# A change to a kernel

A Trainium2 kernel in raw Bass. Each change is traced through the code before it is run; then its result is given, and at the end why.

## The inputs

From the reference program:

~~~python
kernel_name = 'mk_vit_tower_d1_tok_img768_r4_afa6cb'
~~~

The reference program's inputs, by name, type and shape:

~~~text
x: float32 [8, 3, 128, 128]
L0_tok_ln_gamma: float32 [3840]
L0_tok_ln_beta: float32 [3840]
L0_tok_w: float32 [3840, 192]
L0_tok_b: float32 [192]
L0_attn_qkv_w: float32 [576, 192]
L0_attn_qkv_b: float32 [576]
L0_attn_out_w: float32 [192, 192]
L0_attn_out_b: float32 [192]
L0_ffn_router_w: float32 [8, 192]
L0_ffn_w1: float32 [8, 192, 768]
L0_ffn_b1: float32 [8, 768]
L0_ffn_w2: float32 [8, 768, 192]
L0_ffn_b2: float32 [8, 192]
~~~

## The kernel

This version passes the check below. Parts that the changes do not touch are left out, as marked.

~~~python
from contextlib import ExitStack
import concourse.bass as bass
from concourse import mybir
F32 = mybir.dt.float32
F32R = mybir.dt.float32r
U32 = mybir.dt.uint32
ALU = mybir.AluOpType
ACT = mybir.ActivationFunctionType
AX_X = mybir.AxisListType.X
P = 128
PATCH = 16
LN_EPS = 1e-5
HEADS = 12
STRIDE = 8
NEG = -1e30
def vit_tower(nc, x, tok_gamma, tok_beta, tok_w, tok_b, qkv_w, qkv_b, out_w, out_b,
              router_w, w1, b1, w2, b2, out):
    B, C, IMG, _ = x.shape
    D = tok_w.shape[1]
    E, _, F = w1.shape
    GRID = IMG // PATCH
    S = GRID * GRID
    T = B * S
    TT = T // P
    HD = D // HEADS
    NK = S // STRIDE
    SHIFTS = 5
    FEAT = SHIFTS * C * PATCH * PATCH
    QR = PATCH // 2
    REM = D - P
    FC = F // P
# ... lines 32 to 34 left out
    HALO = 112
# ... lines 36 to 40 left out
    with ExitStack() as ctx:
        def sb(name, shape, dt=F32):
            return ctx.enter_context(nc.sbuf_tensor(name, shape, dt))
        def sem(name):
            return ctx.enter_context(nc.semaphore(name))
        ps = ctx.enter_context(nc.psum_tensor("ps", [P, 8, 512], F32))
# ... lines 47 to 50 left out
        ident = band[:, BAND0:BAND0 + P]
# ... lines 52 to 57 left out
        group = sb("group", [P, 16])
        group8 = sb("group8", [P, 8])
        tri = sb("tri", [P, NK, 8])
# ... lines 61 to 67 stand in the diff
        iota_e = sb("iota_e", [P, E])
        early = sb("early", [P, C * QR * IMG + 2 * GRID * HALO])
        img = early[:, 0:C * QR * IMG].rearrange("p (c q w) -> p c q w", c=C, q=QR)
# ... lines 71 to 83 left out
        sq = sb("sq", [P, 3, 2, T])
        halo = sb("halo", [P, 4 * T])
        x_halo = halo[:, 0:2 * T].rearrange("p (k t) -> p k t", k=2)
        sq_halo = halo[:, 2 * T:].rearrange("p (k t) -> p k t", k=2)
        W1H, W1L, W1R, W2S = 0, F, 2 * F, 3 * F
        wsplit = [sb(f"wsplit{i}", [P, 3 * F + FC * 2 * D], F32R) for i in range(2)]
# ... lines 90 to 106 left out
        raw = sb("raw", [P, 9 * 2 * P])
        wraw = raw[0:WROWS, :].rearrange("p (n d) -> p n d", n=9)
# ... lines 109 to 115 stand in the diff
        bn = sb("bn", [P, 2, TT, 6])
        mv = sb("mv", [P, 2, TT, 2])
# ... lines 118 to 124 left out
        G, TG = 2, 2 * P
        vv = shifted[:, 0:TT * 2 * D].rearrange("p (t s n) -> p t s n", t=TT, s=2)
        qk_prod = shifted[:, TT * 2 * D:TT * 2 * D + G * 4 * TG].rearrange("p (g s k t) -> p g s k t", g=G, s=2, k=2)
        vbd = shifted[:, TT * 5 * D:TT * 5 * D + B * D].rearrange("p (b n) -> p b n", b=B)
        part_sum = [a.rearrange("p (r t n) -> p r t n", r=2, t=2) for a in (halo[:, 4 * D:8 * D], raw[:, 8 * D:12 * D])]
        PROWS = HEADS * (NK + 2)
# ... lines 131 to 137 stand in the diff
        pr = sb("pr", [P, TT, HEADS, NS])
        mx = sb("mx", [P, TT, HEADS])
        den = sb("den", [P, TT, HEADS])
        rden = sb("rden", [P, TT, HEADS])
# ... lines 142 to 144 left out
        acc = h2
        n2t = big_r[:, 4 * T:8 * T].rearrange("p (k t) -> p k t", k=4)
        g_hi = big_r[:, 8 * T:12 * T].rearrange("p (k t) -> p k t", k=4)
        g_lo = big_r[:, 12 * T:16 * T].rearrange("p (k t) -> p k t", k=4)
        NG = 4
        gf = early[:, STAGE:STAGE + NG * T].rearrange("p (k t) -> p k t", k=NG)
        lg = sb("lg", [P, TT, E])
        top = sb("top", [P, TT, 8])
        topi = sb("topi", [P, TT, 8], U32)
        topf = sb("topf", [P, TT, 8])
# ... lines 155 to 161 stand in the diff
        d_img = [sem(f"d_img{c}") for c in range(C)]
        d_wsh = [[sem(f"d_wsh{half}_{s}") for s in range(SHIFTS)] for half in range(2)]
        d_stage = [sem("d_stage0"), sem("d_stage1")]
        s_first_cols = sem("s_first_cols")
        d_prev = [sem(f"d_prev{t}") for t in range(TT)]
        c_edge, c_pick, c_halo0, c_gath0, c_pool, c_band, c_shiftm, c_ones, c_mask, c_euler = (
            sem(n) for n in ("c_edge", "c_pick", "c_halo0", "c_gath0", "c_pool", "c_band", "c_shiftm", "c_ones",
# ... lines 169 to 175 left out
        s_wdup, s_watps, s_wathi, s_watlo = (sem(n) for n in ("s_wdup", "s_watps", "s_wathi", "s_watlo"))
        s_beta, s_bias, s_emb, s_sumsq, s_meansq = (sem(n) for n in ("s_beta", "s_bias", "s_emb", "s_sumsq", "s_meansq"))
        s_first, s_betapart, s_sqpart = (sem(n) for n in ("s_first", "s_betapart", "s_sqpart"))
        s_stat, s_pow, s_u, s_urow = (sem(n) for n in ("s_stat", "s_pow", "s_u", "s_urow"))
        s_t1, s_t2, s_h = (sem(n) for n in ("s_t1", "s_t2", "s_h"))
        s_bn, s_mv, s_ve, s_rs, s_n, s_ndup = (sem(n) for n in ("s_bn", "s_mv", "s_ve", "s_rs", "s_n", "s_ndup"))
# ... lines 182 to 189 stand in the diff
            sem(n) for n in ("s_vbias", "s_row", "s_at", "s_ahi", "s_alo", "s_op", "s_h2"))
# ... lines 191 to 197 stand in the diff
        s_evl, s_acc, s_dve = (sem(n) for n in ("s_evl", "s_acc", "s_dve"))
        block = ctx.enter_context(nc.Block())
        XB = [1, 2, 3, 4, 5, 6]
# ... lines 201 to 213 stand in the diff
        OFF = [0, 1, -1, PATCH, -PATCH]
        def pieces(first, last):
            cut = first + (last - first) // 16 * 16
            return [(first, cut)] + [(cut, last)] * (cut < last)
# ... lines 218 to 245 left out
        def split_low_w2(pool, e, slot):
            st, ws = staged[slot], wsplit[slot]
            pool.wait_ge(s_w1lo, e + 1)
            pool.wait_ge(s_w2hi, e * 2 + 2)
            w2v = ws[:, W2S:].rearrange("p (c n) -> p c n", c=FC)
            nc.gpsimd.tensor_tensor(w2v[:, :, 0:D], st[:, 2 * F:].rearrange("p (c n) -> p c n", c=FC),
                                    w2v[:, :, D:].bitcast(F32), ALU.subtract).then_inc(s_w2lo, 1)
        def copy(o, a):
            return nc.scalar.activation(o, a, ACT.Copy)
        def split_high(slot, part):
            st, ws = staged[slot], wsplit[slot]
            if part < 2:
                to = (W1H, W1R)[part]
                copy(ws[:, to:to + F], st[:, part * F:(part + 1) * F]).then_inc(s_w1hi, 1)
            else:
                c = slice((part - 2) * FC // 2, (part - 1) * FC // 2)
                copy(ws[:, W2S:].rearrange("p (c n) -> p c n", c=FC)[:, c, D:],
                     st[:, 2 * F:].rearrange("p (c n) -> p c n", c=FC)[:, c]).then_inc(s_w2hi, 1)
        def small_dmas(sp):
# ... lines 265 to 269 left out
            sp.dma_start(b1raw[:], b1.rearrange("e (c p) -> (e c) p", p=P)).then_inc(d_small, 16)
            sp.dma_start(qkvb_row[:], every(qkv_b)).then_inc(d_rows, 16)
            sp.dma_start(outb_row[:], every(out_b)).then_inc(d_rows, 16)
            for n, (o, m) in enumerate(((0, P), (P, REM), (D, P), (D + P, REM))):
                sp.dma_start(bqk[0:m, n:n + 1], qkv_b[o:o + m].unsqueeze(1),
                             allow_slow_non_contiguous=True).then_inc(d_bqk, 16)
# ... lines 276 to 283 stand in the diff
            for n, (a, b) in enumerate(order):
                lhs, rhs = (x_of(a), w_of(b)) if x_stationary else (w_of(b), x_of(a))
                mm = nc.tensor.matmul(dst, lhs, rhs, start=(first and n == 0), stop=(last and n == 4))
            return mm
# ... lines 288 to 299 left out
        def _(sp):
# ... lines 301 to 305 left out
            for half in range(2):
                for s in range(SHIFTS):
                    lo = half * P + OFF[s]
                    first, last = max(0, lo), min(2 * P, lo + P)
# ... lines 310 to 315 left out
            for c in range(C):
# ... lines 317 to 320 left out
                sp.dma_start(w_halo[64 + PATCH * c:64 + PATCH * (c + 1)], above_below).then_inc(d_halo_w, 16)
            sp.dma_start(tokb_row[:], tok_b.unsqueeze(0)).then_inc(d_tokb, 16)
            small_dmas(sp)
            sp.wait_ge(s_xt, XGROUPS)
# ... lines 325 to 330 stand in the diff
                for a, z in pieces(1, P):
                    sp.dma_start(vv[a:z, t, 1], vv[a - 1:z - 1, t, 0]).then_inc(d_prev[t], 16)
            with sp.Fori(1, E // 2) as i:
                for slot in range(2):
                    sp.wait_ge(s_w1lo, i * 2 + slot - 1)
                    sp.wait_ge(s_w2lo, i * 2 + slot - 1)
# ... lines 337 to 343 left out
        def _(pool):
            nc.gpsimd.memset(gb_nat[:, :, 2, :], 1.0).then_inc(c_ones, 1)
            step = [0]
            def then(ins):
                step[0] += 1
                ins.then_inc(c_pool, 1)
                pool.wait_ge(c_pool, step[0])
            then(nc.gpsimd.memset(band[:], 0.0))
            then(nc.gpsimd.affine_select(out=band[:], in_=band[:], compare_op=ALU.not_equal, fill=1.0,
                                         base=BAND0, pattern=[[-1, 432]], channel_multiplier=1))
# ... lines 354 to 361 left out
            for pick, base, per in ((pick_left, PICK0 * PATCH, PATCH),
                                    (pick_right, PICK0 * PATCH - (PATCH - 1), PATCH),
                                    (pick_last, PICK0 - (P - PATCH), 1)):
                nc.gpsimd.affine_select(out=pick, in_=pick, compare_op=ALU.not_equal, fill=1.0, base=base,
                                        pattern=[[-per, PICKW]], channel_multiplier=1).then_inc(c_pick, 1)
# ... lines 367 to 369 left out
            nc.gpsimd.memset(ones_f[:], 1.0).then_inc(c_ones, 1)
            nc.gpsimd.memset(euler[:], 2.718281828459045).then_inc(c_euler, 1)
# ... lines 372 to 385 stand in the diff
                                         channel_multiplier=1))
            then(nc.gpsimd.memset(group[:], 1.0))
            then(nc.gpsimd.affine_select(out=group[:], in_=group[:], compare_op=ALU.is_ge, fill=0.0,
                                         base=0, pattern=[[-8, 16]], channel_multiplier=1))
            then(nc.gpsimd.affine_select(out=group[:], in_=group[:], compare_op=ALU.is_ge, fill=0.0,
                                         base=7, pattern=[[8, 16]], channel_multiplier=-1))
            then(nc.gpsimd.tensor_tensor(group8[:], group[:, 0:8], group[:, 8:16], ALU.add))
            then(nc.gpsimd.memset(tri[:], 0.0))
            then(nc.gpsimd.affine_select(out=tri[:], in_=tri[:], compare_op=ALU.is_ge, fill=NEG,
                                         base=0, pattern=[[-1, NK], [1, 8]], channel_multiplier=0))
# ... lines 396 to 398 left out
            then(nc.gpsimd.affine_select(out=near[:], in_=near[:], compare_op=ALU.not_equal, fill=NEG,
                                         base=0, pattern=[[-1, 2], [-8, 16]], channel_multiplier=1))
            then(nc.gpsimd.affine_select(out=near[:, 1], in_=near[:, 1], compare_op=ALU.not_equal, fill=NEG,
                                         base=0, pattern=[[-S, 16]], channel_multiplier=1))
            for e in range(E):
                nc.gpsimd.memset(iota_e[:, e:e + 1], float(e)).then_inc(c_mask, 1)
            pool.wait_ge(s_wlo, 3)
            pool.wait_ge(s_beta, 1)
# ... lines 407 to 413 stand in the diff
                                        neg_half[:, 0:2], ALU.pow).then_inc(s_rs, 1)
            pool.wait_ge(c_ones, 3)
            for g in range(G):
                ts = slice(2 * g, 2 * g + 2)
                pool.wait_ge(s_stat, g + 1)
                nc.gpsimd.tensor_tensor(st4[:, 5, ts], st4[:, 4, ts], neg_half[:, ts], ALU.pow).then_inc(s_pow, 1)
# ... lines 420 to 425 stand in the diff
                for s in range(2):
                    nc.gpsimd.tensor_tensor(part_sum[g][:, s].rearrange("p t (g d) -> p t g d", d=HD),
                                            vv[:, ts, s].rearrange("p t (g d) -> p t g d", d=HD),
                                            pr[:, ts, :, NK + s].unsqueeze(3).broadcast_to([P, 2, HEADS, HD]),
                                            ALU.mult).then_inc(s_nvp, 1)
# ... lines 431 to 450 left out
        def _(act):
# ... lines 452 to 457 left out
            for g in range(XGROUPS):
# ... lines 459 to 461 left out
                for out_t, s_done in ((xh, s_xhi), (sq, s_xsq)):
                    if out_t is xh:
                        dst = xh[:, c:2 * C:C, :]
                    else:
                        dst = sq[:, c]
                    dst = dst.rearrange("p k (b y w) -> p k b y w", b=B, w=GRID)[:, :, :, :, 4 * wh:4 * wh + 4]
                    nc.scalar.activation(dst, src, ACT.Copy if out_t is xh else ACT.Square).then_inc(s_done, 1)
            for k in range(2):
                for wh in range(2):
                    act.wait_ge(s_ht, 2 * k + wh + 1)
                    src = ps[:, HB[2 * k + wh], :].rearrange("p (w y h b) -> p h b y w", w=4, b=B, h=2)
                    dst = x_halo[:, k].rearrange("p (b y w) -> p b y w", b=B, y=GRID)[:, :, :, 4 * wh:4 * wh + 4]
# ... lines 474 to 487 left out
            def small_high(n):
                rem, _, _, col = WGROUPS[n]
# ... lines 490 to 522 left out
            def transposed_q(g):
                cols = slice(g * TG, (g + 1) * TG)
                act.wait_ge(s_qt, g + 1)
                nc.scalar.activation(qt[:, 0, cols], ps[:, QB[g], 0:TG], ACT.Identity,
                                     bias=bqk[:, 0:1]).then_inc(s_qtsb, 1)
                nc.scalar.activation(qt[0:REM, 1, cols], ps[0:REM, QB[g], TG:2 * TG], ACT.Identity,
# ... lines 529 to 535 stand in the diff
                                     scale=float(HD) ** -0.5).then_inc(s_exp, 1)
            def transposed_p(g):
                act.wait_ge(s_ptps, g + 1)
                copy(ptsb[:, g * TG:(g + 1) * TG], ps[0:PROWS, PTB[g], 0:TG]).then_inc(s_pt, 1)
            def last_columns_again(which, g, dst):
                for t in (2 * g, 2 * g + 1):
                    act.wait_ge(s_n, which * TT + t + 1)
                    copy(dst[:, t, D:], dst[:, t, P:D]).then_inc(s_ndup, 1)
            last_columns_again(0, 0, n1)
            high_parts(0, s_nt, NTB, nt, s_nhi)
            act.wait_ge(d_bqk, 16 * BQK_DMAS)
# ... lines 547 to 570 stand in the diff
                last_columns_again(1, g, n2)
                high_parts(g, s_n2t, N2B, n2t, s_n2hi)
            def pair(i, last, first=False):
                for j in range(2 * FC):
                    k, f, slot = i * (2 * FC) + j, j % FC, j // FC
# ... lines 576 to 591 left out
        def _(pe):
# ... lines 593 to 598 left out
            dst = ps[:, 0, 0:2 * (SHIFTS - 1) * 9].rearrange("p (h s k) -> p s h k", h=2, s=SHIFTS - 1)
# ... lines 600 to 747 left out
            def nx(cols):
                return lambda a: nt[:, a, cols]
            def wx_(cols):
                return lambda b: wat[:, b, cols]
            def transposed_q(g):
                cols = slice(g * TG, (g + 1) * TG)
                triple(ps[:, QB[g], 0:TG], nx(cols), wx_(slice(0, P)), False)
                triple(ps[0:REM, QB[g], TG:2 * TG], nx(cols), wx_(slice(P, D)), False).then_inc(s_qt, 1)
            def transposed_k(g):
                cols = slice(g * TG, (g + 1) * TG)
                triple(ps[:, KB[g], 0:TG], nx(cols), wx_(slice(D, D + P)), False)
# ... lines 759 to 783 stand in the diff
            def scores_of(g):
                return ps[:, SB[g], 0:2 * HEADS * NS].rearrange("p (t g s) -> p t g s", t=2, s=NS)
            def strided_scores(g):
                pe.wait_ge(s_qtsb, 2 * g + 2)
                pe.wait_ge(s_kbd, 2 * g + 2)
                for n, (m, kbd, heads) in enumerate(((P, kbd_a, slice(0, 8)), (REM, kbd_b, slice(8, HEADS)))):
                    for b in range(4 * g, 4 * g + 4):
# ... lines 791 to 806 stand in the diff
                    mm = nc.tensor.transpose(ps[0:PROWS, PTB[g], n * P:(n + 1) * P],
                                             pr[:, 2 * g + n].rearrange("p g s -> p (g s)"), ident)
                mm.then_inc(s_ptps, 1)
            def strided_values(g):
                pe.wait_ge(s_vbd, 2 * g + 2)
                pe.wait_ge(s_pt, g + 1)
                for b in range(4 * g, 4 * g + 4):
                    n = b // 2 % 2
                    mm = nc.tensor.matmul(ps[b % 2 * S:(b % 2 + 1) * S, PVB[g], n * D:(n + 1) * D],
                                          ptsb[:, b * S:(b + 1) * S], vbd[0:PROWS, b], start=True, stop=True)
                mm.then_inc(s_pv, 1)
# ... lines 818 to 821 left out
            def projection(g):
                pe.wait_ge(s_ahi, g + 1)
                pe.wait_ge(s_alo, g + 1)
                for n in range(2):
                    tok = slice((2 * g + n) * P, (2 * g + n + 1) * P)
# ... lines 827 to 836 stand in the diff
                                      wat[:, part, OUT0:OUT0 + D].bitcast(F32), start=(n == 0), stop=(n == 2))
            mm.then_inc(s_vbias, 1)
            pe.wait_ge(s_t2, 2)
            pe.wait_ge(s_nhi, 1)
# ... lines 841 to 881 stand in the diff
                c0 = (j % FC) * P
                if j % FC == 0:
                    pe.wait_ge(s_w1m, i * 2 + j // FC + 1)
                    pe.wait_ge(s_w1lo, i * 2 + j // FC + 1)
                triple(ps[:, HPB[j % 4], :], lambda a: n2t[:, a, :],
                       lambda b: ws[:, offs[b] + c0:offs[b] + c0 + P], False).then_inc(s_mm1, 1)
            def layer2(i, j):
                f, slot = j % FC, j // FC
                w2c = wsplit[slot][:, W2S + f * 2 * D:W2S + (f + 1) * 2 * D]
# ... lines 891 to 893 left out
                for t in range(TT):
                    tok = slice(t * P, (t + 1) * P)
# ... lines 896 to 904 left out
            for g in range(G):
# ... lines 906 to 910 left out
                for j in range(EARLY):
                    if (g, j) == (0, 1):
                        transposes(1, n2, s_n, lambda t: TT + t + 1, N2B, s_n2t, s_ndup)
                    mm = triple(ps[:, HPB[j], cols], lambda a: n2t[:, a, cols],
                                lambda b: wsplit[0][:, offs[b] + j * P:offs[b] + (j + 1) * P], False)
                    if g == 1:
# ... lines 917 to 947 stand in the diff
        @block.vector
        def _(dve):
            def tt(o, a, b, op):
                return nc.vector.tensor_tensor(o, a, b, op)
# ... lines 952 to 995 left out
            for half in range(2):
                for s in range(SHIFTS):
                    dve.wait_ge(d_wsh[half][s], loads_of(half, s))
                    for c in range(C):
# ... lines 1000 to 1004 left out
                        else:
                            dve.wait_ge(s_merge, half * C * SHIFTS + (s - 1) * C + c + 1)
                            ins = nc.vector.scalar_tensor_tensor(out=dst, in0=src, scalar=gam, in1=dst,
# ... lines 1008 to 1079 left out
            def normalised(which, g, src, dst):
                dve.wait_ge(s_rs, which * G + g + 1)
                for t in (2 * g, 2 * g + 1):
                    nc.vector.tensor_scalar(dst[:, t, 0:D], src[:, t], mv[:, which, t, 0:1],
                                            rs[:, which, t:t + 1], ALU.subtract, ALU.mult).then_inc(s_n, 1)
            def low_parts(g, hi_ready, banks, dst, done):
                dve.wait_ge(hi_ready, g + 1)
# ... lines 1087 to 1092 stand in the diff
            dve.wait_ge(s_bias, 1)
            embedding(0)
# ... lines 1095 to 1099 left out
            low_parts(0, s_nhi, NTB, nt, s_nlo)
            embedding(1)
            statistics(0, 1, h, s_h, lambda t: t + 1)
# ... lines 1103 to 1119 stand in the diff
                for n, m in enumerate((P, REM)):
                    for s in range(2):
                        nc.vector.scalar_tensor_tensor(
                            out=qk_prod[0:m, g, s, n, s:TG], in0=ps[0:m, KB[g], n * TG:(n + 1) * TG - s],
                            scalar=bqk[0:m, 2 + n:3 + n], in1=qt[0:m, n, g * TG + s:(g + 1) * TG],
                            op0=ALU.add, op1=ALU.mult).then_inc(s_prod, 1)
# ... lines 1126 to 1144 left out
            def outputs(g):
                ts = slice(2 * g, 2 * g + 2)
                acc_g = part_sum[g]
                dve.wait_ge(s_pv, g + 1)
                dve.wait_ge(s_nv, g + 1)
                tt(acc_g[:, 1], acc_g[:, 0], ps[:, PVB[g], 0:2 * D].rearrange("p (t n) -> p t n", t=2),
                   ALU.add).then_inc(s_pvn, 1)
                dve.wait_ge(s_pvn, g + 1)
                dve.wait_ge(s_rden, g + 1)
# ... lines 1154 to 1172 stand in the diff
            def residual(g):
                dve.wait_ge(s_op, g + 1)
                ts = slice(2 * g, 2 * g + 2)
                tt(h2[:, ts], h[:, ts], ps[:, OB[g], 0:2 * D].rearrange("p (t n) -> p t n", t=2),
                   ALU.add).then_inc(s_h2, 1)
# ... lines 1178 to 1182 left out
            low_parts(0, s_n2hi, N2B, n2t, s_n2lo)
            normalised(1, 1, h2, n2)
# ... lines 1185 to 1191 stand in the diff
                    nc.vector.max(top[:, t], lg[:, t]).then_inc(s_gtop, 1)
                dve.wait_ge(s_gtop, TT)
                tt(gs[:, 0], top[:, :, 1], top[:, :, 0], ALU.subtract).then_inc(s_gsub, 1)
            def their_experts():
                for t in range(TT):
                    nc.vector.max_index(topi[:, t], top[:, t], lg[:, t]).then_inc(s_gidx, 1)
# ... lines 1198 to 1202 left out
            def gate_values():
                dve.wait_ge(s_gexp, 1)
                link(nc.vector.tensor_scalar(gs[:, 0], gs[:, 1], 1.0, None, ALU.add))
                link(nc.vector.reciprocal(gs[:, 2], gs[:, 0]))
                link(tt(gs[:, 3], gs[:, 1], gs[:, 2], ALU.mult))
                for n in range(2):
# ... lines 1209 to 1228 stand in the diff
                                                       op0=ALU.mult, op1=ALU.add).then_inc(s_evl, 1)
                    for t in (t0, t0 + 1):
                        dve.wait_ge(s_evl, e * TT + t + 1)
                        nc.vector.scalar_tensor_tensor(out=acc[:, t], in0=ps[:, AB[t], D:2 * D],
                                                       scalar=gates[:, t, bass.ds(e, 1)], in1=t_a[:, t],
                                                       op0=ALU.mult, op1=ALU.add).then_inc(s_acc, 1)
            def pair(i, last, first=False):
                for slot in range(2):
# ... lines 1237 to 1248 stand in the diff
            low_hidden(0, 0)
            low_hidden(0, 1)
# ... lines 1251 to 1275 left out
~~~

## The check

Each version is built for the chip and then run in the instruction-level simulator with its race detector on. The run must end, and the outputs must be finite and agree with the reference within bounds. A version can fail by a data race, a semaphore race, a deadlock, NaN or inf, wrong values, a read of memory that it has not written, or a refusal by the build. The simulator fills memory that was never written with NaN and refuses most reads of bytes that still belong to an earlier tile. The race detector takes semaphore waits and drains, with what follows from them, as order. Queue order serves between TensorE's matmuls and transposes, except in the row-tile case below; on another engine it does not order a compute instruction's write after an earlier compute instruction's read, whatever the distance. It also counts as data races, when nothing orders them, two engines on one PSUM bank and 32-partition quadrant, reads included; two matmuls from different row tiles of one tiling mode into one bank and quadrant; and two Pool instructions in which different Q7 cores both read or both write the same 16 partitions, the cores being counted from each operand's start partition. A wait on an engine's compute instruction covers its earlier compute instructions. Most reads of SBUF or PSUM bytes last written under another tensor's name are refused, padding included.

## Change 1, to the kernel above

~~~diff
--- before.py
+++ after.py
@@ -61,7 +61,8 @@
         tri_p = sb("tri_p", [P, NK, 8])
         near = sb("near", [P, 2, 16])
         mask = sb("mask", [P, NK + 2])
-        head_of_row = sb("head_of_row", [P, 8])
+        head_of_row = sb("head_of_row", [P, 32])
+        place = sb("place", [P, HEADS, NK + 2])
         head_of_key = sb("head_of_key", [P, HEADS])
         sel = sb("sel", [P, 2, HEADS, NK + 2])
         mask_x = sb("mask_x", [P, 2, HEADS, NK + 2])
@@ -109,7 +110,6 @@
         wat = sb("wat", [P, 3, SPAN], F32R)
         b1raw = sb("b1raw", [E * FC, P])
         b1t = sb("b1t", [P, E * FC])
-        b2sb = sb("b2sb", [E, D])
         bqk = sb("bqk", [P, 4])
         bias_v = sb("bias_v", [P, 2])
         const_row = sb("const_row", [P, D])
@@ -131,7 +131,9 @@
         ptsb = halo[0:PROWS, 3 * T:4 * T]
         qt = sq[:, 0, :, :]
         kbd_a = sq[:, 1, 1, :].rearrange("p (i g k) -> p i g k", i=G, g=8)
+        near_t = sq[:, 1, 0, :].rearrange("p (g t) -> p g t", g=G)
         sq_part = sq[:, 2, 1, :]
+        b2_rows = sq[:, 0:2].rearrange("p a b t -> p (a b t)")[:, 0:E * D]
         kbd_b = sq[:, 2, 0, 0:B * 4 * NK].rearrange("p (i g k) -> p i g k", i=G, g=4)
         NS = NK + 2
         sc = sb("sc", [P, TT, HEADS, NS])
@@ -155,7 +157,6 @@
         oh = sb("oh", [P, 2, TT, E])
         gs = sb("gs", [P, 4, TT])
         gates = sb("gates", [P, TT, E])
-        gt = halo[0:E, 0:T].rearrange("e (t p) -> e t p", t=TT)
         lgt = halo[0:E, T:2 * T]
         d_gb, d_halo_w, d_tokb, d_rows, d_small, d_bqk, d_out = (
             sem(n) for n in ("d_gb", "d_halo_w", "d_tokb", "d_rows", "d_small", "d_bqk", "d_out"))
@@ -182,8 +183,8 @@
         s_nt, s_nhi, s_nlo = (sem(n) for n in ("s_nt", "s_nhi", "s_nlo"))
         s_qt, s_qtsb, s_kt, s_kbd = (sem(n) for n in ("s_qt", "s_qtsb", "s_kt", "s_kbd"))
         s_vps, s_vbd, s_tok, s_vtok = (sem(n) for n in ("s_vps", "s_vbd", "s_tok", "s_vtok"))
-        s_mask, s_maskx, s_prod, s_sps, s_mx, s_sub, s_exp, s_rden = (
-            sem(n) for n in ("s_mask", "s_maskx", "s_prod", "s_sps", "s_mx", "s_sub", "s_exp", "s_rden"))
+        s_mask, s_maskx, s_prod, s_nearps, s_nearsb, s_sps, s_mx, s_sub, s_exp, s_rden = (
+            sem(n) for n in ("s_mask", "s_maskx", "s_prod", "s_nearps", "s_nearsb", "s_sps", "s_mx", "s_sub", "s_exp", "s_rden"))
         s_ptps, s_pt, s_pv, s_nvp, s_nv, s_pvn, s_ao, s_aodup = (
             sem(n) for n in ("s_ptps", "s_pt", "s_pv", "s_nvp", "s_nv", "s_pvn", "s_ao", "s_aodup"))
         s_vbias, s_row, s_at, s_ahi, s_alo, s_op, s_h2 = (
@@ -191,7 +192,7 @@
         s_n2t, s_n2hi, s_n2lo = (sem(n) for n in ("s_n2t", "s_n2hi", "s_n2lo"))
         s_rl, s_rlsb, s_rt, s_gsub, s_gexp, s_gtop, s_gidx, s_gate = (
             sem(n) for n in ("s_rl", "s_rlsb", "s_rt", "s_gsub", "s_gexp", "s_gtop", "s_gidx", "s_gate"))
-        s_gtps, s_gt, s_b2, s_b2add = (sem(n) for n in ("s_gtps", "s_gt", "s_b2", "s_b2add"))
+        d_b2, s_b2add = (sem(n) for n in ("d_b2", "s_b2add"))
         s_mm1, s_gelu, s_ghi, s_glo, s_mm2 = (sem(n) for n in ("s_mm1", "s_gelu", "s_ghi", "s_glo", "s_mm2"))
         s_w1hi, s_w2hi, s_w1m, s_w1lo, s_w2lo = (
             sem(n) for n in ("s_w1hi", "s_w2hi", "s_w1m", "s_w1lo", "s_w2lo"))
@@ -201,13 +202,12 @@
         HB = [1, 2, 3, 4]
         WB = [5, 6, 7, 5]
         EMB0, SQB, UB, BETAB = 1, 6, 0, 7
-        NTB, QB, KB, VB, VRB, SB = (6, 5), (2, 4), (1, 3), (0, 7, 0, 7), (2, 1, 4, 3), (6, 5)
-        PTB, PVB, ATB, OB, N2B = (6, 5), (0, 7), (2, 1), (6, 5), (4, 3)
-        RB, VBB = 6, 7
-        EARLY = 2
+        NTB, QB, KB, VB, VRB, NB, SB = (6, 5), (2, 4), (1, 3), (6, 5), (1, 6, 3, 5), (2, 4), (0, 7)
+        PTB, PVB, ATB, OB, N2B = (2, 4), (0, 7), (1, 6), (2, 4), (3, 5)
+        RB, VBB, RTB = 7, 5, 6
+        EARLY = 3
         LAG = 3
         HPB = [0, 1, 2, 3]
-        GTB = HPB[(2 * FC - LAG - 1) % 4]
         AB = [4, 5, 6, 7]
         WGROUPS = [(0, 0, 4, 0), (1, 0, 4, 0), (0, 4, 4, 384), (1, 4, 4, 384)]
         XGROUPS = 2 * C
@@ -276,8 +276,7 @@
             for rows, n, o in ((slice(0, P), 0, 2 * D), (slice(0, REM), 1, 2 * D + P), (slice(REM, P), 1, 2 * D + P)):
                 sp.dma_start(bias_v[rows, n:n + 1], qkv_b[o:o + rows.stop - rows.start].unsqueeze(1),
                              allow_slow_non_contiguous=True).then_inc(d_bqk, 16)
-            sp.dma_start(b2sb[:], b2).then_inc(d_bqk, 16)
-        SMALL_DMAS, BQK_DMAS = 4, 8
+        SMALL_DMAS, BQK_DMAS = 4, 7
         def triple(dst, x_of, w_of, x_stationary, first=True, last=True):
             order = ((0, 0), (0, 1), (1, 0), (2, 2), (3, 2)) if x_stationary else \
                 ((0, 0), (1, 0), (0, 1), (2, 2), (3, 2))
@@ -325,6 +324,8 @@
             load_expert(sp, 0, 0)
             sp.wait_ge(s_ht, 4)
             load_expert(sp, 1, 1)
+            sp.wait_ge(s_sps, G)
+            sp.dma_start(b2_rows, b2.rearrange("e d -> (e d)").unsqueeze(0).broadcast_to([P, E * D])).then_inc(d_b2, 16)
             sp.wait_ge(s_first_cols, 2)
             for t in range(TT):
                 sp.wait_ge(s_vtok, t + 1)
@@ -372,14 +373,20 @@
             nc.gpsimd.memset(neg_half[:], -0.5).then_inc(c_ones, 1)
             then(nc.gpsimd.memset(head_of_row[:], 1.0))
             then(nc.gpsimd.affine_select(out=head_of_row[:], in_=head_of_row[:], compare_op=ALU.is_ge, fill=0.0,
-                                         base=0, pattern=[[-HD, 8]], channel_multiplier=1))
+                                         base=0, pattern=[[-HD, 32]], channel_multiplier=1))
             then(nc.gpsimd.affine_select(out=head_of_row[:], in_=head_of_row[:], compare_op=ALU.is_ge, fill=0.0,
-                                         base=HD - 1, pattern=[[HD, 8]], channel_multiplier=-1))
+                                         base=HD - 1, pattern=[[HD, 32]], channel_multiplier=-1))
             then(nc.gpsimd.memset(head_of_key[:], 1.0))
             then(nc.gpsimd.affine_select(out=head_of_key[:], in_=head_of_key[:], compare_op=ALU.is_ge, fill=0.0,
                                          base=0, pattern=[[-(NK + 2), HEADS]], channel_multiplier=1))
             then(nc.gpsimd.affine_select(out=head_of_key[:], in_=head_of_key[:], compare_op=ALU.is_ge, fill=0.0,
                                          base=NK + 1, pattern=[[NK + 2, HEADS]], channel_multiplier=-1))
+            then(nc.gpsimd.memset(place[:], 0.0))
+            for q in range(4):
+                heads = slice(q // 2 * 8, min(HEADS, q // 2 * 8 + 8))
+                to = place[:, heads, NK + q % 2]
+                then(nc.gpsimd.affine_select(out=to, in_=to, compare_op=ALU.not_equal, fill=1.0, base=-32 * q,
+                                             pattern=[[-1, heads.stop - heads.start]], channel_multiplier=1))
             then(nc.gpsimd.memset(sel[:], 0.0))
             then(nc.gpsimd.affine_select(out=sel[:, :, :, 0:NK], in_=sel[:, :, :, 0:NK], compare_op=ALU.not_equal, fill=1.0,
                                          base=0, pattern=[[-S, 2], [0, HEADS], [-STRIDE, NK]],
@@ -407,7 +414,6 @@
             nc.gpsimd.memset(vv[0:1, :, 1], 0.0).then_inc(s_first_cols, 1)
             nc.gpsimd.memset(qk_prod[:, :, 1, :, 0:1], 0.0).then_inc(s_first_cols, 1)
             split_low_w1(pool, 0, 0)
-            split_low_w2(pool, 0, 0)
             def rstd(which, g):
                 pool.wait_ge(s_ve, which * G + g + 1)
                 nc.gpsimd.tensor_tensor(rs[:, which, 2 * g:2 * g + 2], ve[:, which, 2 * g:2 * g + 2],
@@ -420,6 +426,8 @@
                 if g == 0:
                     rstd(0, 0)
             rstd(0, 1)
+            pool.wait_ge(s_nlo, 1)
+            split_low_w2(pool, 0, 0)
             def near_values(g):
                 ts = slice(2 * g, 2 * g + 2)
                 pool.wait_ge(s_exp, g + 1)
@@ -529,7 +537,10 @@
                                      bias=bqk[0:REM, 1:2]).then_inc(s_qtsb, 1)
             def values(t):
                 act.wait_ge(s_tok, t + 1)
-                copy(vv[:, t, 0], ps[:, VB[t], 0:D]).then_inc(s_vtok, 1)
+                copy(vv[:, t, 0], ps[:, VB[t // 2], t % 2 * D:(t % 2 + 1) * D]).then_inc(s_vtok, 1)
+            def near_rows(g):
+                act.wait_ge(s_nearps, g + 1)
+                copy(near_t[:, g], ps[:, NB[g], 0:TG]).then_inc(s_nearsb, 1)
             def exponentials(g):
                 act.wait_ge(s_sub, g + 1)
                 nc.scalar.activation(pr[:, 2 * g:2 * g + 2], sc[:, 2 * g:2 * g + 2], ACT.Exp,
@@ -547,24 +558,26 @@
             transposed_q(0)
             last_columns_again(0, 1, n1)
             values(0)
+            values(1)
             high_parts(1, s_nt, NTB, nt, s_nhi)
-            values(1)
+            near_rows(0)
+            transposed_q(1)
+            exponentials(0)
+            near_rows(1)
+            transposed_p(0)
+            values(2)
+            values(3)
+            exponentials(1)
+            transposed_p(1)
             act.wait_ge(s_emb, G + 1)
             act.wait_ge(d_stage[1], 16 * STAGE_DMAS)
             split_high(1, 0)
-            transposed_q(1)
-            values(2)
-            exponentials(0)
-            values(3)
-            transposed_p(0)
-            exponentials(1)
-            transposed_p(1)
-            split_high(1, 1)
             for g in range(G):
                 act.wait_ge(s_ao, g + 1)
                 copy(ao[:, 2 * g:2 * g + 2, D:], ao[:, 2 * g:2 * g + 2, P:D]).then_inc(s_aodup, 1)
                 high_parts(g, s_at, ATB, aot, s_ahi)
             nc.scalar.activation(table_in[:], neg_half[:, 0:1], ACT.Gelu)
+            split_high(1, 1)
             split_high(1, 2)
             split_high(1, 3)
             for g in range(G):
@@ -759,25 +772,15 @@
                 triple(ps[0:REM, KB[g], TG:2 * TG], nx(cols), wx_(slice(D + P, 2 * D)), False).then_inc(s_kt, 1)
             def values(t):
                 own = slice(t * P, (t + 1) * P)
-                if t >= 2:
-                    pe.wait_ge(s_vtok, t - 1)
-                triple(ps[:, VB[t], 0:D], nx(own), wx_(slice(2 * D, 3 * D)), True).then_inc(s_tok, 1)
+                triple(ps[:, VB[t // 2], t % 2 * D:(t % 2 + 1) * D], nx(own), wx_(slice(2 * D, 3 * D)), True).then_inc(s_tok, 1)
             def repeated_v(t):
-                pe.wait_ge(s_vtok, t + 1)
-                if t == 0:
-                    pe.wait_ge(s_qtsb, 2)
-                elif t == 1:
-                    pe.wait_ge(s_prod, 4)
-                elif t == 2:
-                    pe.wait_ge(s_qtsb, 4)
-                else:
-                    pe.wait_ge(s_prod, 8)
+                pe.wait_ge(s_vtok, t // 2 * 2 + 2)
+                pe.wait_ge(s_prod, t // 2 * 4 + 4)
                 for n in range(2):
                     mm = nc.tensor.matmul(ps[0:PROWS, VRB[t], n * D:(n + 1) * D],
                                           sel[:, n].rearrange("p g s -> p (g s)"), vv[:, t, 0], start=True, stop=True)
                 mm.then_inc(s_vps, 1)
             def masks(g):
-                pe.wait_ge(s_nlo, g + 1)
                 pe.wait_ge(s_maskx, 1)
                 nc.tensor.matmul(ps[:, SB[g], 0:2 * HEADS * NS], ident, mask_x[:, :].rearrange("p t g s -> p (t g s)"),
                                  start=True, stop=False)
@@ -791,16 +794,25 @@
                         rows = slice(b % 2 * S, (b % 2 + 1) * S)
                         nc.tensor.matmul(scores_of(g)[rows, b // 2 % 2, heads, 0:NK], qt[0:m, n, b * S:(b + 1) * S],
                                          kbd[0:m, g, :, b % 4 * NK:(b % 4 + 1) * NK], start=False, stop=False)
+            def near_by_heads(g):
+                pe.wait_ge(s_qtsb, 2 * g + 2)
+                pe.wait_ge(s_prod, 4 * g + 4)
+                for n, m in enumerate((P, REM)):
+                    for s in range(2):
+                        q = 2 * n + s
+                        mm = nc.tensor.matmul(ps[32 * q:32 * q + 32, NB[g], 0:TG], head_of_row[0:m, :],
+                                              qk_prod[0:m, g, s, n], start=True, stop=True)
+                mm.then_inc(s_nearps, 1)
             def near_scores(g):
-                pe.wait_ge(s_prod, 4 * g + 4)
-                for n, (m, heads) in enumerate(((P, slice(0, 8)), (REM, slice(8, HEADS)))):
-                    for t in range(2):
-                        for s in range(2):
-                            mm = nc.tensor.matmul(scores_of(g)[:, t, heads, NK + s],
-                                                  qk_prod[0:m, g, s, n, t * P:(t + 1) * P],
-                                                  head_of_row[0:m, 0:heads.stop - heads.start], start=False,
-                                                  stop=(n, t, s) == (1, 1, 1))
+                pe.wait_ge(s_nearsb, g + 1)
+                for t in range(2):
+                    mm = nc.tensor.matmul(scores_of(g)[:, t].rearrange("p g s -> p (g s)"),
+                                          near_t[:, g, t * P:(t + 1) * P], place[:, :].rearrange("p g s -> p (g s)"),
+                                          start=False, stop=(t == 1))
                 mm.then_inc(s_sps, 1)
+            def keep_busy(count):
+                for _ in range(count):
+                    nc.tensor.matmul(ps[:, N2B[1], :], wat[:, 0, 0:P], wat[:, 0, 0:512], start=True, stop=True)
             def transposed_p(g):
                 pe.wait_ge(s_exp, g + 1)
                 for n in range(2):
@@ -827,10 +839,14 @@
                     mm = triple(ps[:, OB[g], n * D:(n + 1) * D], lambda a: aot[:, a, tok],
                                 wx_(slice(OUT0, OUT0 + D)), True, first=False, last=(n == 1))
                 mm.then_inc(s_op, 1)
+            pe.wait_ge(s_u, 1)
+            pe.wait_ge(s_urow, 1)
+            pe.wait_ge(s_meansq, 1)
+            masks(0)
+            masks(1)
             transposes(0, n1, s_n, lambda t: t + 1, NTB, s_nt, s_ndup)
             pe.wait_ge(s_watlo, 4)
             pe.wait_ge(s_wathi, 5)
-            pe.wait_ge(s_meansq, 1)
             pe.wait_ge(d_bqk, 16 * BQK_DMAS)
             for n, (col, part) in enumerate(((0, 0), (0, 1), (1, 2))):
                 mm = nc.tensor.matmul(ps[:, VBB, 0:D], bias_v[:, col:col + 1].broadcast_to([P, P]),
@@ -841,41 +857,41 @@
             pe.wait_ge(s_nlo, 1)
             transposed_q(0)
             transposed_k(0)
-            masks(0)
-            pe.wait_ge(s_u, 1)
-            pe.wait_ge(s_urow, 1)
             values(0)
+            values(1)
+            pe.wait_ge(s_row, 1)
             transposes(1, n1, s_n, lambda t: t + 1, NTB, s_nt, s_ndup)
-            pe.wait_ge(s_row, 1)
-            values(1)
             strided_scores(0)
-            near_scores(0)
+            near_by_heads(0)
             pe.wait_ge(s_t2, TT)
             pe.wait_ge(s_nhi, 2)
             pe.wait_ge(s_nlo, 2)
             transposed_q(1)
+            near_scores(0)
+            transposed_k(1)
             repeated_v(0)
             repeated_v(1)
-            transposed_k(1)
-            masks(1)
+            strided_scores(1)
+            near_by_heads(1)
+            transposed_p(0)
             values(2)
             values(3)
-            strided_scores(1)
             near_scores(1)
-            transposed_p(0)
+            strided_values(0)
             repeated_v(2)
             repeated_v(3)
-            pe.wait_ge(s_vtok, 3)
-            strided_values(0)
             constant_rows(0)
             transposed_p(1)
             transposes(0, ao, s_ao, lambda t: t // 2 + 1, ATB, s_at, s_aodup)
-            pe.wait_ge(s_vtok, TT)
             strided_values(1)
             constant_rows(1)
             projection(0)
+            pe.wait_ge(s_vbd, TT)
+            keep_busy(3)
             transposes(1, ao, s_ao, lambda t: t // 2 + 1, ATB, s_at, s_aodup)
+            keep_busy(3)
             projection(1)
+            keep_busy(3)
             offs = (W1H, W1L, W1R)
             def layer1(i, j):
                 ws = wsplit[j // FC]
@@ -917,31 +933,41 @@
                         mm.then_inc(s_mm1, 1)
             pe.wait_ge(s_rlsb, 1)
             for t in range(TT):
-                mm = nc.tensor.transpose(ps[:, 7, t * E:(t + 1) * E], lgt[:, t * P:(t + 1) * P], ident[0:E, 0:E])
+                mm = nc.tensor.transpose(ps[:, RTB, t * E:(t + 1) * E], lgt[:, t * P:(t + 1) * P], ident[0:E, 0:E])
             mm.then_inc(s_rt, 1)
-            layer1(0, 2)
-            def gated_biases():
+            def last_layer2(fs):
+                i = E // 2 - 1
                 for t in range(TT):
-                    nc.tensor.matmul(ps[:, HPB[t // 2], (t % 2) * D:(t % 2 + 1) * D], gt[:, t], b2sb[:],
-                                     start=True, stop=True).then_inc(s_b2, 1)
+                    tok = slice(t * P, (t + 1) * P)
+                    for f in fs:
+                        j = FC + f
+                        w2c = wsplit[1][:, W2S + f * 2 * D:W2S + (f + 1) * 2 * D]
+                        if t == 0:
+                            pe.wait_ge(s_glo, i * (2 * FC) + j + 1)
+                        if f == 0:
+                            pe.wait_ge(s_acc, (E - 1) * TT + t + 1)
+                        dst = ps[:, AB[t], 0:D]
+                        nc.tensor.matmul(dst, g_hi[:, j % NG, tok], w2c[:, 0:D], start=(f == 0), stop=False)
+                        nc.tensor.matmul(dst, g_hi[:, j % NG, tok], w2c[:, D:], start=False, stop=False)
+                        nc.tensor.matmul(dst, g_lo[:, j % NG, tok], w2c[:, D:], start=False,
+                                         stop=(f == FC - 1)).then_inc(s_mm2, 1)
             def steps(i, last):
                 for j in range(2 * FC):
-                    if j % FC == FC - 1:
+                    if j % FC == FC - 1 and not (last and j >= FC):
                         layer2(i, j)
                     if j + LAG < 2 * FC:
                         layer1(i, j + LAG)
                     elif not last:
                         layer1(i + 1, j + LAG - 2 * FC)
-                    if j % FC < FC - 1:
+                    if last and j >= FC:
+                        if j == FC:
+                            pe.wait_ge(s_w2lo, E)
+                        if j < 2 * FC - 2:
+                            last_layer2((j - FC,))
+                        elif j == 2 * FC - 2:
+                            last_layer2((FC - 2, FC - 1))
+                    elif j % FC < FC - 1:
                         layer2(i, j)
-                    if last and j == 2 * FC - LAG - 1:
-                        pe.wait_ge(s_gate, 1)
-                        for t in range(TT):
-                            mm = nc.tensor.transpose(ps[0:E, HPB[j % 4], t * P:(t + 1) * P], gates[:, t], ident)
-                        mm.then_inc(s_gtps, 1)
-                    if last and j == 2 * FC - LAG:
-                        pe.wait_ge(s_gt, 1)
-                        gated_biases()
             with pe.Fori(0, E // 2 - 1) as i:
                 steps(i, False)
             steps(E // 2 - 1, True)
@@ -1087,6 +1113,16 @@
                 cols = slice(g * TG, (g + 1) * TG)
                 tt(dst[:, 1:4:2, cols], ps[:, banks[g], :].rearrange("p (k t) -> p k t", k=2),
                    dst[:, 0:4:2, cols].bitcast(F32), ALU.subtract).then_inc(done, 1)
+            def key_blocks(g):
+                dve.wait_ge(d_bqk, 16 * BQK_DMAS)
+                dve.wait_ge(s_kt, g + 1)
+                for kbd, m, n, gs_ in ((kbd_a, P, 0, 8), (kbd_b, REM, 1, 4)):
+                    keys = ps[0:m, KB[g], n * TG:(n + 1) * TG:STRIDE]
+                    nc.vector.scalar_tensor_tensor(
+                        out=kbd[0:m, g], in0=keys.unsqueeze(1).broadcast_to([m, gs_, 4 * NK]),
+                        scalar=bqk[0:m, 2 + n:3 + n],
+                        in1=head_of_row[0:m, 0:gs_].unsqueeze(2).broadcast_to([m, gs_, 4 * NK]),
+                        op0=ALU.add, op1=ALU.mult).then_inc(s_kbd, 1)
             patch_statistics(0)
             dve.wait_ge(s_urow, 1)
             less_mean(0)
@@ -1103,17 +1139,8 @@
             dve.wait_ge(d_rows, 16)
             dve.wait_ge(s_vbias, 1)
             tt(const_row[:], ps[:, VBB, 0:D], outb_row[:], ALU.add).then_inc(s_row, 1)
+            key_blocks(0)
             normalised(0, 1, h, n1)
-            def key_blocks(g):
-                dve.wait_ge(d_bqk, 16 * BQK_DMAS)
-                dve.wait_ge(s_kt, g + 1)
-                for kbd, m, n, gs_ in ((kbd_a, P, 0, 8), (kbd_b, REM, 1, 4)):
-                    keys = ps[0:m, KB[g], n * TG:(n + 1) * TG:STRIDE]
-                    nc.vector.scalar_tensor_tensor(
-                        out=kbd[0:m, g], in0=keys.unsqueeze(1).broadcast_to([m, gs_, 4 * NK]),
-                        scalar=bqk[0:m, 2 + n:3 + n],
-                        in1=head_of_row[0:m, 0:gs_].unsqueeze(2).broadcast_to([m, gs_, 4 * NK]),
-                        op0=ALU.add, op1=ALU.mult).then_inc(s_kbd, 1)
             def near_products(g):
                 dve.wait_ge(s_first_cols, 2)
                 dve.wait_ge(s_qtsb, 2 * g + 2)
@@ -1154,19 +1181,18 @@
                 tt(ao[:, ts, 0:D].rearrange("p t (g d) -> p t g d", d=HD),
                    acc_g[:, 1].rearrange("p t (g d) -> p t g d", d=HD),
                    rden[:, ts].unsqueeze(3).broadcast_to([P, 2, HEADS, HD]), ALU.mult).then_inc(s_ao, 1)
-            key_blocks(0)
             near_products(0)
             low_parts(1, s_nhi, NTB, nt, s_nlo)
             scores(0)
+            key_blocks(1)
+            near_products(1)
             v_blocks(0)
             v_blocks(1)
-            key_blocks(1)
-            near_products(1)
             denominators(0)
             scores(1)
+            outputs(0)
             v_blocks(2)
             v_blocks(3)
-            outputs(0)
             denominators(1)
             low_parts(0, s_ahi, ATB, aot, s_alo)
             outputs(1)
@@ -1185,7 +1211,7 @@
             low_parts(1, s_n2hi, N2B, n2t, s_n2lo)
             def two_largest():
                 dve.wait_ge(s_rt, 1)
-                nc.vector.tensor_copy(lg[:, :, :], ps[:, 7, 0:TT * E].rearrange("p (t e) -> p t e", t=TT))\
+                nc.vector.tensor_copy(lg[:, :, :], ps[:, RTB, 0:TT * E].rearrange("p (t e) -> p t e", t=TT))\
                     .then_inc(s_acc, TT)
                 dve.wait_ge(s_acc, TT)
                 for t in range(TT):
@@ -1209,20 +1235,28 @@
                     link(tt(oh[:, n], oh[:, n], gs[:, 2 + n].unsqueeze(2).broadcast_to([P, TT, E]), ALU.mult))
                 tt(gates[:], oh[:, 0], oh[:, 1], ALU.add).then_inc(s_gate, 1)
                 dve.wait_ge(s_gate, 1)
-            def add_biases():
-                dve.wait_ge(s_gtps, 1)
-                nc.vector.tensor_copy(gt[:], ps[0:E, GTB, :].rearrange("e (t p) -> e t p", t=TT)).then_inc(s_gt, 1)
-                for t in range(TT):
-                    dve.wait_ge(s_b2, t // 2 * 2 + 2)
-                    tt(acc[:, t], acc[:, t], ps[:, HPB[t // 2], (t % 2) * D:(t % 2 + 1) * D],
-                       ALU.add).then_inc(s_b2add, 1)
-                dve.wait_ge(s_b2add, TT)
+            def add_bias(e, t):
+                if t == 0:
+                    dve.wait_ge(d_b2, 16)
+                dve.wait_ge(s_acc, e * TT + t + 1)
+                nc.vector.scalar_tensor_tensor(out=acc[:, t], in0=b2_rows[:, bass.ds(e * D, D)],
+                                               scalar=gates[:, t, bass.ds(e, 1)], in1=acc[:, t],
+                                               op0=ALU.mult, op1=ALU.add).then_inc(s_b2add, 1)
             def low_hidden(i, j):
                 dve.wait_ge(s_ghi, i * (2 * FC) + j + 1)
                 tt(g_lo[:, j % NG], gf[:, j % NG], g_hi[:, j % NG].bitcast(F32), ALU.subtract).then_inc(s_glo, 1)
+            def add_last_expert():
+                e = E - 1
+                for t in range(TT):
+                    dve.wait_ge(s_b2add, e * TT + t + 1)
+                    dve.wait_ge(s_mm2, e * (FC * TT) + (FC - 2) * TT + 2 * t + 2)
+                    nc.vector.scalar_tensor_tensor(out=acc[:, t], in0=ps[:, AB[t], 0:D],
+                                                   scalar=gates[:, t, e:e + 1], in1=acc[:, t],
+                                                   op0=ALU.mult, op1=ALU.add).then_inc(s_acc, 1)
             def add_expert(e):
                 for t0 in range(0, TT, 2):
                     for t in (t0, t0 + 1):
+                        dve.wait_ge(s_b2add, e * TT + t + 1)
                         dve.wait_ge(s_mm2, e * (FC * TT) + (FC - 1) * TT + t + 1)
                         nc.vector.scalar_tensor_tensor(out=t_a[:, t], in0=ps[:, AB[t], 0:D],
                                                        scalar=gates[:, t, bass.ds(e, 1)], in1=acc[:, t],
@@ -1237,12 +1271,16 @@
                     for j in range(LAG, FC + LAG):
                         if j == FC + LAG - 2:
                             if last and slot == 1:
-                                add_biases()
-                            add_expert(i * 2 + slot)
+                                add_last_expert()
+                            else:
+                                add_expert(i * 2 + slot)
                         if not (last and slot == 1 and j >= FC):
                             low_hidden(i, slot * FC + j)
                         if first and slot == 0 and j == LAG:
                             gate_values()
+                        if LAG < j < FC + LAG - 2:
+                            for t in ((0, 1), (2,), (3,))[j - LAG - 1]:
+                                add_bias(i * 2 + slot, t)
             dve.wait_ge(s_rl, 2)
             nc.vector.tensor_copy(lgt[:], ps[0:E, RB, :]).then_inc(s_rlsb, 1)
             two_largest()
~~~

### Trace

1. Hunks in order.
- SBUF: `head_of_row` widens to 32 columns; `place` is new; `b2sb` and `gt` go; `near_t` and `b2_rows` become views of `sq`.
- Semaphores: `s_nearps`, `s_nearsb` and `d_b2` arrive; `s_gtps`, `s_gt` and `s_b2` go.
- Banks: VB=(6,5), VRB=(1,6,3,5), NB=(2,4), SB=(0,7), PTB=(2,4), ATB=(1,6), OB=(2,4), N2B=(3,5), RB=7, VBB=5, RTB=6; EARLY=3.
- SP: `BQK_DMAS` drops to 7, and a broadcast DMA into `b2_rows` is added.
- Pool: `place` is built, and `split_low_w2` moves behind `s_nlo`.
- ACT: `values(t)` reads a half bank, `near_rows` is added, and the calls are reordered.
- PE: values are packed two to a bank, masks move early, and `near_by_heads`, `keep_busy` and `last_layer2` are added.
- DVE: `key_blocks` moves early, and `add_bias` and `add_last_expert` are added.

2. Shapes. HEADS=12 and NS=10 give PROWS=120. With img768, D=192 and REM=64 fit the code's `REM = D - P`, and HD=16. A value tile is 192 columns, so two take 384 of a bank's 512.

3. `head_of_row` and `place`. Column j of `head_of_row` is 1 for rows 16j..16j+15. Columns 8..31 are zero on all 128 rows. `near_by_heads` writes quadrants 0, 32, 64 and 96 of NB with M=32 each, so all 128 partitions of `near_t` are defined when `near_rows` copies them. `place` holds 1 where p = 32q + idx. For q=3 that is partitions 96..99, heads 8..11, column NK+1. The product adds the near scores to columns 8 and 9 and zero elsewhere. No NaN and no wrong column.

4. Is `near_scores` still one accumulation group? `masks(g)` opens it with `start=True` over 240 columns of bank 0 or 7. VBB is now 5, and NTB, VB, NB, QB and KB avoid 0 and 7. No printed matmul restarts either bank before `near_scores` ends. The readers of UB and BETAB are in left-out lines. PE waits `s_u`, `s_urow` and `s_meansq` first; whether these cover the BETAB reader cannot be read from the printed lines.

5. Bank 6 at first values. `transposes(0...)` fills NTB[0]=6, and ACT's high part and DVE's low part read it. PE's `pe.wait_ge(s_nlo, 1)` stands before `values(0)`, and `low_parts` itself waits `hi_ready`. The old contents have been read.

6. PE then issues `values(0)` and `values(1)` back to back. With VB[t // 2] the first writes ps[:, 6, 0:192] and increments `s_tok` to 1. The second writes ps[:, 6, 192:384] and raises it to 2. The removed `if t >= 2: pe.wait_ge(s_vtok, t - 1)` leaves no wait in `values` at all.

7. ACT's side is `act.wait_ge(s_tok, t + 1)`, then a copy of bank 6, columns 0:192 for t=0. The wait is met at `s_tok` 1, when `values(1)` may be about to start or streaming. Does another wait put ACT's copy after `values(1)`? The call before it is `last_columns_again(0, 1, n1)`, which needs `s_n` 3 and 4 from DVE's `normalised(0, 1, ...)`. DVE reaches that after `key_blocks(0)`, which waits `s_kt` 1. PE increments that in `transposed_k(0)`, ahead of both values. The other DVE waits there (`s_vbias`, `d_rows`) are earlier PE or DMA events, and `s_rs` comes from Pool's `rstd`, after DVE's statistics of h. None of these follows `values(1)`.

8. Does anything put `values(1)` after ACT's copy? Between the two PE calls there is nothing. The first `s_vtok` wait on PE is in `repeated_v(0)`, much later. So PE's write and ACT's read of bank 6, all four quadrants, are unordered. The columns are disjoint, but the Trainium skill's PSUM page says TensorE writing and ScalarE reading one bank and quadrant collide even at disjoint columns, and that order must be kept by bank and quadrant.

9. Second pair. `values(2)` and `values(3)` use bank 5. ACT reaches `values(2)` after `transposed_p(0)`, whose `s_ptps` 1 precedes both on PE. It waits `s_tok` 3 and reads columns 0:192 while `values(3)` may write 192:384. This is the same conflict. For t=1 and t=3 the wait is 2 or 4, which covers both writes. By contrast, `repeated_v` waits `s_vtok` at `t // 2 * 2 + 2`, which treats the pair as a unit; ACT's wait does not.

10. Attention order, checked for deadlock. PE `near_scores(0)` needs `s_nearsb` 1, from ACT `near_rows(0)` after `high_parts(1)`, whose transposes precede it. `strided_scores(1)` needs `s_kbd` 4, from DVE `key_blocks(1)` after `scores(0)`, which needs `s_sps` 1. `values(2)` on ACT needs PE `values(2)`, which needs only `transposed_p(0)`. `outputs(0)` needs `s_pv` 1, and `strided_values(0)` needs `s_vbd` 2, given by `v_blocks(0)` and `v_blocks(1)` earlier. The chain moves forward.

11. `b2_rows` covers `qt` and `near_t`. SP waits `s_sps` G=2, PE's last read of `near_t(1)`. DVE's reads of `qt` precede via `s_prod` 8. The store is ordered, and `add_bias` waits `d_b2` 16.

12. Recycled banks. `repeated_v(0)` in bank 1 follows `s_prod` 4; `repeated_v(1)` in bank 6 follows `s_vtok` 2. PTB[0]=2 follows `s_exp`, which lies behind `s_nearsb`. `keep_busy` on bank 5 follows `s_vbd` TT.

13. Tail counts. `add_bias` runs at j = LAG+1..LAG+3 when FC=6, covering t = (0,1), (2), (3), before `add_expert` waits `s_b2add` e*4+t+1. In `last_layer2((FC-2, FC-1))` each t increments `s_mm2` twice, so (FC-2)*TT + 2t + 2 is exact.

14. Weighing. The tail, `near_t` and `b2_rows` hold. The PE write and ACT read in bank 6 have no ordering wait in either direction, whatever the timing, and bank 5 repeats it. Nothing found is met earlier, so the forecast is a data race on a PSUM bank between `values(1)` on TensorE and ACT's copy for `values(0)`.

Verdict before the run: it fails with a data race (chance of passing: 5 in 100).

### Result

The version failed with a data race.

~~~text
PsumBankConflict: PSUM bank conflict (core 0): Activation READ(ps) and the earlier PE WRITE(ps) both use PSUM bank 6, partitions 0-31, and nothing orders them: the earlier instruction is PE instruction #236 and engine Activation is only synchronized with PE instructions through #231.
Prior Instruction I-1068 :  PE Matmult out=[dt.float32@ps_set+3264:[[4096, 128], [1, 192]]] in=[dt.float32r@wat_set+1936:[[2328, 128], [1, 192]], dt.float32r@nt_set+1664:[[2048, 128], [1, 128]]] start_tensor_calc=False stop_tensor_calc=True tile_size=(128, 128) tile_position=(0, 0)  update:S[s_tok]++1
Current Instruction I-458 : ACT Activation wait:S[s_tok]>=1 out=[dt.float32@shifted_set:[[5760, 128], [1, 192]]] in=[dt.float32@ps_set+3072:[[4096, 128], [1, 192]], 0, 1, 0] func=ActivationFunctionType.Copy  update:S[s_vtok]++1
~~~

## Trying a fix

Step 7 found it, step 8 closed the other direction. The read's offset 3072 is bank 6, column 0; the write's 3264 is column 192, `values(1)`. PE #231 ends `values(0)`, #236 `values(1)`, so `s_tok` 1 is one tile short. Step 9's bank 5 shares the line.

~~~diff
--- before.py
+++ after.py
@@ -537,5 +537,5 @@
                                      bias=bqk[0:REM, 1:2]).then_inc(s_qtsb, 1)
             def values(t):
-                act.wait_ge(s_tok, t + 1)
+                act.wait_ge(s_tok, t // 2 * 2 + 2)
                 copy(vv[:, t, 0], ps[:, VB[t // 2], t % 2 * D:(t % 2 + 1) * D]).then_inc(s_vtok, 1)
             def near_rows(g):
~~~

ACT now waits for `s_tok` 2 or 4, so both tiles of a bank are written before either copy reads it. No deadlock follows: `values(1)` and `values(3)` come straight after their partners on PE with no wait between. The remaining risk is a fault the first one hid, likely at the early masks in banks 0 and 7, whose earlier readers are in left-out lines. A pass is likely. Chance of passing: 86 in 100.

The patched version passed the check.

The run confirms that the new wait ends the reported conflict and that no fault in the masks' banks was hidden behind it; the patched version was not run on a chip. The patch cures the fault and keeps the packing. It gives up the overlap of the first tile's copy with the second tile's matmuls, which the bank rule forbids. Bank 5 is mended by the same line, though no run tested it alone.

## Why change 1 failed

The deciding rule is in the Trainium skill's PSUM page: TensorE writing and ScalarE reading one bank and quadrant collide even at disjoint columns.

In the kernel before the change, adjacent tiles sat in banks 0 and 7, so a wait for a tile's own matmuls was enough, and `pe.wait_ge(s_vtok, t - 1)` guarded the reuse of each bank.

On a chip an overlap in time raises `PSUM_COLLISION` and can corrupt the read, so a chip can be harmed (not run).

The trace in hindsight. The forecast was right, and steps 6 to 8 decided it. Step 9's second conflict, in bank 5, is not shown by the message; the printed code supports it, and the patched version no longer has it. Step 4 left the BETAB reader to left-out lines, and the run of the patched version raises no objection there. Step 13 assumes FC=6, which fits the three-entry tuple indexed by `j - LAG - 1`. The checks of deadlock order and tail counts in steps 10 and 13 agree with the patched version's run in the simulator.

To carry over. When a change packs two matmul outputs into one PSUM bank, check every write to that bank and quadrant against a read of it by another engine, not just the write of the reader's own columns: either the read waits for the write, as in this patch, or the write waits for the read. Outputs in different quadrants of the bank need no such order.
